# A change to a kernel

A Trainium2 kernel in raw Bass. Each change is traced through the code before it is run; then its result is given, and at the end why.

## The inputs

From the reference program:

~~~python
kernel_name = 'mk_cond_resid_d4_seqx_r4_9d0153'
~~~

The reference program's inputs, by name, type and shape:

~~~text
x: float32 [32, 64, 1024]
itok_B_78_3631: int32 [32]
itok_B_0_15: int32 [32]
itok_B_1_14: int32 [32]
itok_B_2_6: int32 [32]
L0_cond_log_dt: float32 [64]
L0_cond_C: float32 [64, 64, 2]
L0_cond_log_A_real: float32 [64, 64]
L0_cond_A_imag: float32 [64, 64]
L0_cond_D: float32 [64]
L1_cond_weight: float32 [16, 1024, 1024]
L2_cond_weight: float32 [16, 1024, 1024]
L3_cond_W_gate: float32 [2752, 1024]
L3_cond_W_up: float32 [2752, 1024]
L3_cond_W_down: float32 [1024, 2752]
L3_cond_A_gate: float32 [1, 16, 16, 1024]
L3_cond_B_gate: float32 [1, 16, 2752, 16]
L3_cond_A_up: float32 [1, 16, 16, 1024]
L3_cond_B_up: float32 [1, 16, 2752, 16]
L3_cond_A_down: float32 [1, 16, 16, 2752]
L3_cond_B_down: float32 [1, 16, 1024, 16]
~~~

## The kernel

This version passes the check below. Parts that the changes do not touch are left out, as marked.

~~~python
import math
from contextlib import ExitStack
import concourse.bass as bass
from concourse import mybir
F32 = mybir.dt.float32
F32R = mybir.dt.float32r
I32 = mybir.dt.int32
ALU = mybir.AluOpType
ACT = mybir.ActivationFunctionType
P = 128
B, H, L = 32, 64, 1024
LT = L // P
ROWS = B * H
NS = 64
KB = 32
KPAD = P + L
# ... lines 17 to 23 stand in the diff
NPICK = 16
STEPS = (B + NPICK) // 2
SPARE = 3
ROOM = STEPS + 2
assert STEPS % 2 == 0 and ROOM <= B
FF = 2752
FT = -(-FF // P)
F0 = 12
F1 = FT - F0
TILE = 512
NTILE = ROWS // TILE
TB = TILE // H
R = 16
NPAN = 2 + 2 * F0 + 1 + LT + 2 * F1 + 1 + LT
RAW = 4
PANB = 12
AD0 = 2 + 2 * F0
GU1 = AD0 + 1 + LT
AD1 = GU1 + 2 * F1
# ... lines 43 to 48 stand in the diff
PI = float.fromhex("0x1.921fb4p+1")
TWO_PI = 2 * math.pi
TWO_PI_1 = 6.28125
TWO_PI_2 = round((TWO_PI - TWO_PI_1) * 2 ** 19) / 2 ** 19
# ... lines 53 to 56 left out
def build(nc, ins, out):
    with ExitStack() as ctx:
        sem = lambda name: ctx.enter_context(nc.semaphore(name))
        def sb(stack, name, shape, dt=F32):
            return stack.enter_context(nc.sbuf_tensor(name, shape, dt))
        kpad = nc.dram_tensor("kpad", [H, KPAD], F32).ap()
        lora_a = nc.dram_tensor("picked_a", [NTILE, 2, P, TB, LT * R], F32).ap()
        lora_ad = nc.dram_tensor("picked_ad", [NTILE, P, TB, FT * R], F32).ap()
        lora_b = nc.dram_tensor("picked_b", [NTILE, 2 * FT, P, P], F32).ap()
        lora_bd = nc.dram_tensor("picked_bd", [NTILE, LT, P, P], F32).ap()
# ... lines 67 to 81 stand in the diff
            lenf = sb(s, "lenf", [P, B])
            lpos = sb(s, "lpos", [P, LT])
            lmask = sb(s, "lmask", [P, LT, B])
            kk = sb(s, "kk", [P, 2 * KB])
            quarter = sb(s, "quarter", [P, 4])
            ex = sb(s, "ex", [P, 12, H])
            exi = sb(s, "exi", [P, 2, H], I32)
            dta = sb(s, "dta", [P, 2, H])
            ct = sb(s, "ct", [P, 2, H])
            ang = sb(s, "ang", [P, CH, 2 * KB])
            turn = sb(s, "turn", [P, CH, 2 * KB])
            mag = sb(s, "mag", [P, CH, 2 * KB])
            red = sb(s, "red", [P, CH, 2 * KB])
            red2 = sb(s, "red2", [P, CH, KB])
            sin1 = sb(s, "sin1", [P, CH, 2 * KB])
            sin2 = sb(s, "sin2", [P, CH, KB])
            ge = sb(s, "ge", [P, CH, 2 * KB])
            ksb = sb(s, "ksb", [KB, CH, KB])
            zrow = sb(s, "zrow", [H, P])
            masked = sb(s, "masked", [P, 2, 2, LT, B])
            picki = sb(s, "picki", [2, B], I32)
            tri = sb(s, "tri", [2, B, B])
            seqs = sb(s, "seqs", [2, B])
# ... lines 105 to 132 stand in the diff
        consts = sem("consts")
        zero_set = sem("zero_set")
        zero_out = sem("zero_out")
# ... lines 136 to 138 left out
        u_in = [sem(f"u_in{i}") for i in range(2)]
# ... lines 140 to 148 left out
        k_out = sem("k_out")
        conv_done = sem("conv_done")
        conv_free = sem("conv_free")
        x1_done = sem("x1_done")
        w_in = [sem(f"w_in{i}") for i in range(WC)]
        table_ready = sem("table_ready")
        ident_set = sem("ident_set")
        mask_set = sem("mask_set")
        w_hi = sem("w_hi")
        w_lo = sem("w_lo")
# ... lines 159 to 163 left out
        step_added = sem("step_added")
        lora_out = sem("lora_out")
        raw_in = [sem(f"raw_in{i}") for i in range(RAW)]
        hi_ready = sem("hi_ready")
        lo_ready = sem("lo_ready")
        panel_done = sem("panel_done")
        rows_done = sem("rows_done")
        xh_ready = sem("xh_ready")
        xl_ready = sem("xl_ready")
# ... lines 173 to 177 left out
        act_ready = sem("act_ready")
        d_added = sem("d_added")
        y_out = sem("y_out")
        block = ctx.enter_context(nc.Block())
        PAIRS = H // 2
# ... lines 183 to 185 left out
            return ps[:, i, :]
        @block.sync
        def _(sp):
# ... lines 189 to 227 stand in the diff
                count = sp.value_load(turns[layer:layer + 1, 0:1], min_val=B // 4, max_val=STEPS // 2)
                with sp.Fori(0, count) as it:
                    for half in range(2):
                        pick = sp.value_load(table[layer:layer + 1, 0, bass.ds(it * 2 + half, 1)],
                                             min_val=0, max_val=NPICK - 1)
                        for c in range(WC):
# ... lines 234 to 240 stand in the diff
            def room(count):
                sp.wait_ge(lo_ready, count + 1)
            def load_adapter(n, count, t, k):
                room(count)
                load(n, count, lora_a[bass.ds(t, 1), k].rearrange("t p b w -> (t p) (b w)"))
            def load_down_adapter(n, t, first, tiles):
                room(t * NPAN + n)
                sp.dma_start(raw[:, n % RAW, 0:TB * tiles * R].rearrange("p (b w) -> p b w", b=TB),
                             lora_ad[bass.ds(t, 1), :, :, first * R:(first + tiles) * R]
                             .rearrange("t p b w -> (t p) b w")).then_inc(raw_in[n % RAW], 32)
            def load_gate_up(n, t, j, pan):
                room(t * NPAN + j * 4 + n)
# ... lines 253 to 260 stand in the diff
                for k in range(2):
                    load_gate_up(2 + k, t, 0, k)
                with sp.Fori(0, F0 // 2 - 1) as j:
# ... lines 264 to 268 left out
                for o in range(LT):
                    room(t * NPAN + (AD0 + 1 + o))
                    load(AD0 + 1 + o, 0, ins["wd0"][o])
                for k in range(2):
                    load_gate_up(GU1 + k, t, 0, 2 * F0 + k)
                with sp.Fori(0, F1 // 2 - 1) as j:
                    for k in range(4):
                        load_gate_up(GU1 + 2 + k, t, j, j * 4 + (2 * F0 + 2 + k))
                for k in range(2):
                    load_gate_up(AD1 - 2 + k, t, 0, 2 * FT - 2 + k)
                load_down_adapter(AD1, t, F0, F1)
                for o in range(LT):
                    room(t * NPAN + (AD1 + 1 + o))
# ... lines 282 to 287 stand in the diff
        def _(pool):
            pool.memset(zrow[:], 0.0).then_inc(zero_set, 1)
            pool.iota(kk[:, 0:KB], pattern=[[1, KB]], base=0, channel_multiplier=0,
                      allow_small_or_imprecise_dtypes=True).then_inc(consts, 1)
            pool.iota(kk[:, KB:2 * KB], pattern=[[KB, KB]], base=0, channel_multiplier=0,
                      allow_small_or_imprecise_dtypes=True).then_inc(consts, 1)
            pool.iota(lpos[:], pattern=[[P, LT]], base=0, channel_multiplier=1,
# ... lines 295 to 302 left out
            pool.iota(seqs[:], pattern=[[1, B]], base=0, channel_multiplier=0,
                      allow_small_or_imprecise_dtypes=True).then_inc(consts, 1)
            pool.iota(steps[:], pattern=[[1, ROOM]], base=0, channel_multiplier=0,
                      allow_small_or_imprecise_dtypes=True).then_inc(consts, 1)
            for k in range(2):
                pool.iota(spare[:, k].rearrange("l (t u) -> l t u", u=2), pattern=[[0, ROOM // 2], [2 - k, 2]],
                          base=B, channel_multiplier=0,
                          allow_small_or_imprecise_dtypes=True).then_inc(consts, 1)
            pool.memset(X[:, B:B + SPARE], 0.0).then_inc(consts, 1)
# ... lines 312 to 322 stand in the diff
                    pool.dma_start(lora_ad[tile, :, b].rearrange("t p w -> (t p) w"),
                                   ins["lora_ad"][one].rearrange("a p w -> (a p) w")).then_inc(lora_out, 16)
                    pool.dma_start(lora_b[tile, :, b * R:(b + 1) * R].rearrange("t a r w -> (t a) (r w)"),
# ... lines 326 to 331 stand in the diff
            pool.affine_select(out=ident[:], in_=ident[:], compare_op=ALU.not_equal, fill=1.0, base=0,
                               pattern=[[-1, P]], channel_multiplier=1).then_inc(ident_set, 1)
            pool.wait_ge(rows_done, 1)
            pool.memset(lora_mask, 0.5).then_inc(mask_set, 1)
            pool.wait_ge(mask_set, 1)
            pool.affine_select(out=lora_mask, in_=lora_mask, compare_op=ALU.is_ge, fill=0.0, base=0,
                               pattern=[[-R, TB], [0, H]], channel_multiplier=1).then_inc(mask_set, 1)
# ... lines 339 to 349 stand in the diff
            nc.scalar.activation(ex[:, 8:10], ex[:, 8:10], ACT.Sin).then_inc(half_sin, 1)
            def sines(c):
                act.wait_ge(mag_arg, c + 1)
                nc.scalar.activation(mag[:], mag[:], ACT.Exp).then_inc(exp_done, 1)
                act.wait_ge(sin_arg, c + 1)
                nc.scalar.activation(sin1[:], red[:], ACT.Sin).then_inc(sin_done, 1)
                nc.scalar.activation(sin2[:], red2[:], ACT.Sin).then_inc(sin_done, 1)
            def kernel_out(c):
                act.wait_ge(kmm_done, c + 1)
                if not isinstance(c, int) or c > 0:
                    act.wait_ge(k_out, c * 16)
                nc.scalar.activation(ksb[:], ps[0:KB, KBANK, :].rearrange("a (c b) -> a c b", c=CH),
                                     ACT.Copy).then_inc(k_copied, 1)
                act.wait_ge(k_ready, c + 1)
                dst = kpad[bass.ds(c * CH, CH), P:KPAD].rearrange("c (a b) -> a c b", a=KB)
                act.dma_start(dst, ksb[:]).then_inc(k_out, 16)
            sines(0)
            kernel_out(0)
            with act.Fori(1, NCHUNK) as c:
                sines(c)
                kernel_out(c)
            def cut_chunk(g, c):
                act.wait_ge(w_in[c], (g + 1) * 16)
                act.wait_ge(chunk_done, g * WC + (c + 1))
                nc.scalar.activation(wh[:, c], W[:, c], ACT.Copy).then_inc(w_hi, 1)
            def copy_product(g, half, o):
                act.wait_ge(chunk_done, g * WC + (2 * o + 2 + WC))
                nc.scalar.activation(prod[:, half, o * WN:(o + 1) * WN], bank(2 * half + o),
                                     ACT.Copy).then_inc(prod_copied, 1)
            def step_rows_hi(s, half, added):
                seqs = [act.value_load(table[layer:layer + 1, 1 + k, bass.ds(s, 1)],
                                       min_val=0, max_val=B + SPARE - 1) for k in range(2)]
                act.wait_ge(step_added, added)
                for k, seq in enumerate(seqs):
                    nc.scalar.activation(rh[:, half, :, k * H:(k + 1) * H],
                                         X[:, bass.ds(seq, 1)].rearrange("p a l h -> p (a l) h"),
                                         ACT.Copy).then_inc(rows_hi, 1)
            def picked_turn(it, base, first):
                for half in range(2):
                    s = it * 2 + half
                    g = base + s
                    lag = not (first and half == 0)
                    cut_chunk(g, 0)
# ... lines 393 to 401 stand in the diff
            base = 0
            for layer in range(2):
                count = act.value_load(turns[layer:layer + 1, 0:1], min_val=B // 4, max_val=STEPS // 2)
                step_rows_hi(0, 0, base + 2)
                picked_turn(0, base, True)
                with act.Fori(1, count) as it:
                    picked_turn(it, base, False)
                base = base + count * 2
                copy_product(base - 1, 1, 0)
                copy_product(base - 1, 1, 1)
            def come(n, t, j=0):
                act.wait_ge(raw_in[n % RAW], (t * (NPAN // RAW) + j + (n // RAW + 1)) * 32)
                act.wait_ge(panel_done, t * NPAN + j * 4 + (n + 1))
            def cut(n, blocks, t, j=0):
                come(n, t, j)
                nc.scalar.activation(ph[:, n % 2, 0:blocks * P], raw[:, n % RAW, 0:blocks * P],
                                     ACT.Copy).then_inc(hi_ready, 1)
            def cut_adapter(n, blocks, t):
                come(n, t)
                nc.scalar.activation(
                    ph[:, n % 2, 0:blocks * P].rearrange("p (k b r) -> p b k r", b=TB, r=R),
# ... lines 423 to 437 stand in the diff
                cut(3, LT + 1, t)
                with act.Fori(0, F0 // 2 - 1) as j:
                    for k in range(2):
# ... lines 441 to 453 left out
                with act.Fori(0, F1 // 2 - 1) as j:
# ... lines 455 to 465 left out
                cut_rows((t + 1) % NTILE)
# ... lines 467 to 471 left out
        def _(dve):
            V = nc.vector
            linked = [0]
            def link(ins, before=0):
                linked[0] += 1
                ins.then_inc(dve_link, 1)
                dve.wait_ge(dve_link, before + linked[0])
            def round_turns(t, before=0):
                link(V.tensor_scalar_add(t, t, MAGIC), before)
                link(V.tensor_scalar_add(t, t, -MAGIC), before)
# ... lines 482 to 488 left out
                for d in (5040, 720, 120, 24, 6, 2, 1):
                    link(V.scalar_tensor_tensor(out=q, in0=q, scalar=1 / d, in1=r, op0=ALU.add, op1=ALU.mult))
                link(V.tensor_scalar(two, n, 127.0, float(2 ** 23), ALU.add, ALU.mult))
# ... lines 492 to 497 stand in the diff
            two = exi[:, 0:2].bitcast(F32)
            expm1_of(par[:, 0:2], ex[:, 0:2], ex[:, 2:4], ex[:, 4:6], exi[:, 0:2])
            tt(ex[:, 6:8], ex[:, 4:6], two, ALU.mult)
            tt(ex[:, 6:8], ex[:, 6:8], two, ALU.add)
            link(V.tensor_scalar(ex[:, 6], ex[:, 6], -1.0, None, ALU.mult))
            ar, dt, ai = ex[:, 6], ex[:, 7], par[:, 2]
            tt(dta[:, 0], ar, dt, ALU.mult)
            tt(dta[:, 1], ai, dt, ALU.mult)
            expm1_of(dta[:, 0], ex[:, 0], ex[:, 1], ex[:, 2], exi[:, 0])
            one = exi[:, 0].bitcast(F32)
            tt(ex[:, 2], ex[:, 2], one, ALU.mult)
            link(V.scalar_tensor_tensor(out=ex[:, 3], in0=one, scalar=-1.0, in1=ex[:, 2],
# ... lines 510 to 561 left out
            def quarter_turns(c, before=0):
# ... lines 563 to 566 left out
                link(V.scalar_tensor_tensor(out=red2[:], in0=r, scalar=PI / 2, in1=turn[:, :, 0:KB],
                                            op0=ALU.add, op1=ALU.add), before)
                V.tensor_scalar(red2[:], red2[:], PI, -PI, ALU.min, ALU.max).then_inc(sin_arg, 1)
            def powers(c, before=0):
                dve.wait_ge(exp_done, c + 1)
                dve.wait_ge(sin_done, c * 2 + 2)
                if not isinstance(c, int):
# ... lines 574 to 577 left out
                tt(sin2[:], sin2[:], mag[:, :, KB:2 * KB], ALU.mult, before)
                V.tensor_tensor(out=sin1[:, :, KB:2 * KB], in0=sin1[:, :, KB:2 * KB],
                                in1=over_k(ct[:, 0], c, KB), op=ALU.mult)
                tt(sin2[:], sin2[:], over_k(ct[:, 1], c, KB), ALU.mult, before)
                V.tensor_tensor(out=ge[:, :, KB:2 * KB], in0=sin1[:, :, KB:2 * KB], in1=sin2[:],
                                op=ALU.add).then_inc(ge_ready, 1)
            def add_d(c):
                dve.wait_ge(k_copied, c + 1)
                V.tensor_tensor(out=ksb[0:1, :, 0:1], in0=ksb[0:1, :, 0:1],
                                in1=drow[0:1, bass.ds(c * CH, CH)].unsqueeze(2), op=ALU.add).then_inc(k_ready, 1)
            def add_conv(c, i):
                q = c * (CH // 2) + i
                dve.wait_ge(conv_done, q + 1)
                mi = masked[:, i % 2].rearrange("p e l b -> p e (l b)")
                V.tensor_tensor(out=mi, in0=bank(i % CONVB).rearrange("p (e w) -> p e w", e=2),
# ... lines 593 to 607 stand in the diff
            pick, rank, floor, odd, even, step = (pk[:, i] for i in range(6))
            link(V.tensor_copy(pick, picki[:]))
            tt(pair[:], of_b(pick), over_b(pick, B), ALU.is_equal)
            tt(pair[:], pair[:], tri[:], ALU.mult)
            link(V.reduce_sum(rank, pair[:], axis=mybir.AxisListType.X))
            link(V.tensor_scalar(floor, rank, 0.5, -0.25, ALU.mult, ALU.add))
            round_turns(floor)
            link(V.scalar_tensor_tensor(out=odd, in0=floor, scalar=-2.0, in1=rank, op0=ALU.mult, op1=ALU.add))
            link(V.tensor_scalar(even, odd, -1.0, 1.0, ALU.mult, ALU.add))
            tt(pair[:], of_b(pick), over_b(pick, B), ALU.is_gt)
            tt(pair[:], pair[:], over_b(even, B), ALU.mult)
            link(V.reduce_sum(step, pair[:], axis=mybir.AxisListType.X))
            tt(step, step, floor, ALU.add)
            link(V.reduce_max(found[:, 0, 0:1], step, axis=mybir.AxisListType.X))
# ... lines 622 to 636 stand in the diff
            V.tensor_copy(table[:], found[:, 2:5]).then_inc(table_ready, 1)
            setup_links = linked[0]
            with dve.Fori(0, NCHUNK - 1) as c:
                linked[0] = setup_links
                before = c * CHUNK_LINKS
                add_conv(c, 0)
                phases(c + 1, before)
                add_conv(c, 1)
                add_conv(c, 2)
                quarter_turns(c + 1, before)
                add_conv(c, 3)
                powers(c + 1, before)
# ... lines 649 to 651 left out
                add_conv(c, 6)
                add_conv(c, 7)
                assert linked[0] - setup_links == CHUNK_LINKS
# ... lines 655 to 662 stand in the diff
                V.tensor_tensor(out=wl[:, c], in0=W[:, c], in1=wh[:, c].bitcast(F32),
                                op=ALU.subtract).then_inc(w_lo, 1)
            def place(s, k):
                return dve.value_load(table[layer:layer + 1, 1 + k, bass.ds(s, 1)],
                                      min_val=0, max_val=B + SPARE - 1)
            def step_rows_lo(s, g, half):
                for k in range(2):
                    seq = place(s, k)
                    dve.wait_ge(rows_hi, (g + layer) * 2 + (k + 1))
                    mine = slice(k * H, (k + 1) * H)
                    V.tensor_tensor(out=rl[:, half, :, mine],
                                    in0=X[:, bass.ds(seq, 1)].rearrange("p a l h -> p (a l) h"),
                                    in1=rh[:, half, :, mine].bitcast(F32), op=ALU.subtract).then_inc(rows_cut, 1)
            def add_step(s, g):
                for k in range(2):
                    seq = place(s, k)
                    dve.wait_ge(turned, g + 1)
                    rows = X[:, bass.ds(seq, 1)].rearrange("p a l h -> p (a l) h")
                    ins_ = V.tensor_tensor(out=rows, in0=ps[:, TURN:TURN + 2].rearrange(
                        "p c (l w) -> p (c l) w", w=2 * H)[:, :, k * H:(k + 1) * H], in1=rows, op=ALU.add)
                ins_.then_inc(step_added, 1)
            dve.wait_ge(table_ready, 1)
            base = 0
            for layer in range(2):
                count = dve.value_load(turns[layer:layer + 1, 0:1], min_val=B // 4, max_val=STEPS // 2)
                step_rows_lo(0, base, 0)
                for half in range(2):
                    for c in range(WC):
                        cut_chunk(base + half, c)
                    if half == 1:
                        add_step(0, base)
                    step_rows_lo(half + 1, base + (half + 1), 1 - half)
                with dve.Fori(1, count) as it:
                    for half in range(2):
                        s = it * 2 + half
                        for c in range(WC):
                            cut_chunk(base + s, c)
                        add_step(s - 1, base + s - 1)
                        step_rows_lo(s + 1, base + s + 1, 1 - half)
# ... lines 702 to 709 stand in the diff
                V.tensor_tensor(out=pl[:, n % 2, 0:blocks * P], in0=raw[:, n % RAW, 0:blocks * P],
                                in1=ph[:, n % 2, 0:blocks * P].bitcast(F32),
                                op=ALU.subtract).then_inc(lo_ready, 1)
            def cut_adapter(n, blocks, t):
                dve.wait_ge(hi_ready, t * NPAN + (n + 1))
                way = dict(b=TB, r=R)
                V.tensor_tensor(
                    out=pl[:, n % 2, 0:blocks * P].rearrange("p (k b r) -> p b k r", **way),
                    in0=raw[:, n % RAW, 0:blocks * P].rearrange("p (b k r) -> p b k r", **way),
# ... lines 719 to 729 stand in the diff
                V.tensor_tensor(out=part, in0=prod, in1=mask, op=ALU.mult)
                V.tensor_tensor(out=tmh[:, k], in0=prod, in1=mask, op=ALU.mult).then_inc(th_ready, 1)
                dve.wait_ge(th_ready, t * 3 + (count + 1))
                V.tensor_tensor(out=tml[:, k], in0=part, in1=tmh[:, k].bitcast(F32),
                                op=ALU.subtract).then_inc(t_ready, 1)
            def hidden(pair, at, n, t, j=0):
                count, two_ = t * FT + j * 2 + (pair + 1), pair % 2
                dve.wait_ge(panel_done, t * NPAN + j * 4 + (n + 3))
                dve.wait_ge(sig_ready, count)
                V.tensor_tensor(out=hid[two_], in0=hid[two_], in1=bank(GATE[two_]),
                                op=ALU.mult).then_inc(silu_ready, 1)
                dve.wait_ge(silu_ready, count)
                one = bass.ds(j * 2 + at, 1) if not isinstance(j, int) else slice(at, at + 1)
                hi, lo = acth[:, one].rearrange("p a w -> p (a w)"), actl[:, one].rearrange("p a w -> p (a w)")
                V.tensor_tensor(out=hi, in0=hid[two_], in1=bank(GATE[two_] + 1), op=ALU.mult)
                V.tensor_tensor(out=hid[two_], in0=hid[two_], in1=bank(GATE[two_] + 1),
                                op=ALU.mult).then_inc(hid_ready, 1)
                dve.wait_ge(hid_ready, count)
                V.tensor_tensor(out=lo, in0=hid[two_], in1=hi.bitcast(F32),
                                op=ALU.subtract).then_inc(act_ready, 1)
            def down(o, n, t):
# ... lines 751 to 760 stand in the diff
                cut(3, LT + 1, t)
                adapter(1, 1, 1, BANK_AD, t)
                with dve.Fori(0, F0 // 2 - 1) as j:
# ... lines 764 to 781 left out
                with dve.Fori(0, F1 // 2 - 1) as j:
# ... lines 783 to 794 left out
                cut_rows((t + 1) % NTILE, t + 2)
# ... lines 796 to 802 left out
        def _(pe):
            mm = nc.tensor.matmul
            def kernels(c):
                pe.wait_ge(ge_ready, c + 1)
                if not isinstance(c, int):
                    pe.wait_ge(k_copied, c)
                for h in range(CH):
                    last = mm(ps[0:KB, KBANK, h * KB:(h + 1) * KB], lhsT=ge[:, h, KB:2 * KB],
                              rhs=ge[:, h, 0:KB], start=True, stop=True)
                last.then_inc(kmm_done, 1)
# ... lines 813 to 825 stand in the diff
                                      lhsT=tile[:, d * P:(d + 1) * P], rhs=rows[:, 0:n],
                                      start=d == 0, stop=d == LT - 1)
                    last.then_inc(conv_done, 1)
            kernels(0)
            with pe.Fori(0, NCHUNK - 1) as c:
# ... lines 831 to 835 left out
            for g in range(4):
                convolve(NCHUNK - 1, g)
            def chunk(g, half, c):
                pe.wait_ge(w_lo, g * WC + (c + 1 + WC))
                to = bank(2 * half + c // 2)
                for k in range(WK):
                    at = (c % 2) * WK + k
                    first, end = at == 0, at == LT - 1
                    mm(to, lhsT=rh[:, half, at], rhs=wh[:, c, k], start=first, stop=False)
                    mm(to, lhsT=rh[:, half, at], rhs=wl[:, c, k], start=False, stop=False)
                    last = mm(to, lhsT=rl[:, half, at], rhs=wh[:, c, k], start=False, stop=end)
                last.then_inc(chunk_done, 1)
            def turn_product(g, half):
                pe.wait_ge(prod_copied, g * 2 + 2)
                pe.wait_ge(step_added, g + 2)
                for o in range(LT):
                    last = nc.tensor.transpose(ps[:, TURN + o // 4, (o % 4) * P:(o % 4 + 1) * P],
                                               prod[:, half, o * P:(o + 1) * P], ident[:])
                last.then_inc(turned, 1)
            def picked_turn(it, base, first):
                for half in range(2):
# ... lines 857 to 865 stand in the diff
            pe.wait_ge(table_ready, 1)
            base = 0
            for layer in range(2):
                count = pe.value_load(turns[layer:layer + 1, 0:1], min_val=B // 4, max_val=STEPS // 2)
                picked_turn(0, base, True)
                with pe.Fori(1, count) as it:
# ... lines 872 to 885 stand in the diff
                    mm(bank(bk), lhsT=wh, rhs=ml, start=False, stop=False)
                    last = mm(bank(bk), lhsT=wl, rhs=mh, start=False, stop=end)
                last.then_inc(panel_done, 1)
            def gate_up(pair, n, t, j=0):
                for k in range(2):
# ... lines 891 to 898 stand in the diff
                        gate_up(k, 2 + 2 * k, t, j)
                done = lambda k: t * FT + (k + 1)
                panel(AD0, BANK_AD, F0, acth, actl, t, stop=False,
                      ready={0: done(F0 - 3), F0 - 2: done(F0 - 2), F0 - 1: done(F0 - 1)})
                for o in range(LT):
                    panel(AD0 + 1 + o, DOWN[o % 3], F0, acth, actl, t)
                with pe.Fori(0, F1 // 2) as j:
                    for k in range(2):
                        gate_up(k, GU1 + 2 * k, t, j)
                panel(AD1, BANK_AD, F1, acth, actl, t, start=False,
                      ready={0: done(FT - 3), F1 - 2: done(FT - 2), F1 - 1: done(FT - 1)})
                for o in range(LT):
                    panel(AD1 + 1 + o, DOWN[o % 3], F1, acth, actl, t,
                          extra=((tmh[:, 0], tml[:, 0]), (t_ready, t * 3 + 3)))
def kernel(**inputs):
    import numpy as np
# ... lines 915 to 922 stand in the diff
    picked = lambda w: w.reshape(NPICK, 2, WN, 2, WK, P).transpose(0, 1, 3, 5, 4, 2).reshape(
        NPICK, WC, P, WK, WN)
    pad = FT * P - FF
    tiles = lambda w: np.pad(w, ((0, pad), (0, 0))).reshape(FT, P, LT, P).transpose(0, 3, 2, 1)
    wgu = np.stack([tiles(f["L3_W_gate"]), tiles(f["L3_W_up"])], axis=1).reshape(2 * FT, P, LT * P)
    wd = np.pad(f["L3_W_down"], ((0, 0), (0, pad))).reshape(LT, P, FT, P).transpose(0, 3, 2, 1)
    la = lambda a: a[0].reshape(16, R, LT, P).transpose(0, 3, 2, 1).reshape(16, P, LT * R)
    lad = np.pad(f["L3_A_down"][0], ((0, 0), (0, 0), (0, pad))).reshape(16, R, FT, P)
    lb = lambda b: np.pad(b[0], ((0, 0), (0, pad), (0, 0))).reshape(16, FT, P, R).transpose(0, 1, 3, 2)
    arrays = {
        "u": u,
        "urev": u[::-1],
        "params": np.concatenate([params, params]),
        "D": f["L0_D"].reshape(1, H),
        "length": f["itok_B_78_3631"].reshape(1, B),
        "ids": np.concatenate([f["itok_B_0_15"], f["itok_B_1_14"], f["itok_B_2_6"]]).reshape(1, 3 * B),
# ... lines 939 to 941 left out
        "wd0": wd[:, :, :F0].reshape(LT, P, F0 * P),
        "wd1": wd[:, :, F0:].reshape(LT, P, F1 * P),
        "lora_a": np.stack([la(f["L3_A_gate"]), la(f["L3_A_up"])], axis=1),
        "lora_ad": lad.transpose(0, 3, 2, 1).reshape(16, P, FT * R),
        "lora_b": np.stack([lb(f["L3_B_gate"]), lb(f["L3_B_up"])], axis=2).reshape(16, 2 * FT, R, P),
        "lora_bd": f["L3_B_down"][0].reshape(16, LT, P, R).transpose(0, 1, 3, 2),
# ... lines 948 to 950 left out
    ins = {k: nc.dram_tensor("in_" + k, v.shape, mybir.dt.from_np(v.dtype), kind="ExternalInput").ap()
# ... lines 952 to 957 left out
~~~

## The check

Each version is built for the chip and then run in the instruction-level simulator with its race detector on. The run must end, and the outputs must be finite and agree with the reference within bounds. A version can fail by a data race, a semaphore race, a deadlock, NaN or inf, wrong values, a read of memory that it has not written, or a refusal by the build. The simulator fills memory that was never written with NaN and refuses most reads of bytes that still belong to an earlier tile. The race detector takes semaphore waits and drains, with what follows from them, as order. Queue order serves between TensorE's matmuls and transposes, except in the row-tile case below; on another engine it does not order a compute instruction's write after an earlier compute instruction's read, whatever the distance. It also counts as data races, when nothing orders them, two engines on one PSUM bank and 32-partition quadrant, reads included; two matmuls from different row tiles of one tiling mode into one bank and quadrant; and two Pool instructions in which different Q7 cores both read or both write the same 16 partitions, the cores being counted from each operand's start partition. A wait on an engine's compute instruction covers its earlier compute instructions. Most reads of SBUF or PSUM bytes last written under another tensor's name are refused, padding included.

## Change 1, to the kernel above

~~~diff
--- before.py
+++ after.py
@@ -17,7 +17,6 @@
 CH = 16
 NCHUNK = H // CH
 TG = 4
-UG = 8
 WC = 4
 WK = LT // 2
 WN = L // 2
@@ -43,6 +42,7 @@
 GATE = (0, 2)
 DOWN = (4, 5, 7)
 BANK_A, BANK_AD = 7, 6
+GATHERED = TB * 5 * 16
 TURN = 4
 CHUNK_LINKS = 13
 assert NPAN % RAW == 0 and F0 % 2 == 0 and F1 % 2 == 0
@@ -67,15 +67,16 @@
         X = sb(ctx, "X", [P, B + SPARE, LT, H])
         hid = [X[:, B + k].rearrange("p l h -> p (l h)") for k in range(2)]
         lora_mask = X[:, B + 2].rearrange("p l h -> p (l h)").rearrange("p (b h) -> p b h", h=H)
+        region = nc.sbuf_base
+        REGION = 100 * 1024
         early = ExitStack()
-        ids = sb(early, "ids", [1, 3 * B], I32)
         table = sb(early, "table", [2, 3, ROOM], I32)
         turns = sb(early, "turns", [2, 1], I32)
         tick = sb(early, "tick", [1, 8])
         with ExitStack() as s:
             toep = sb(s, "toep", [P, 2, TG, L])
-            u = sb(s, "u", [P, 2, UG, LT, B])
-            urev = sb(s, "urev", [P, 2, UG, LT, B])
+            u = sb(s, "u", [P, 2, TG, LT, B])
+            urev = sb(s, "urev", [P, 2, TG, LT, B])
             par = sb(s, "par", [P, 5, H])
             drow = sb(s, "drow", [1, H])
             leni = sb(s, "leni", [P, B], I32)
@@ -105,28 +106,32 @@
             steps = sb(s, "steps", [2, ROOM])
             spare = sb(s, "spare", [2, 2, ROOM])
             pk = sb(s, "pk", [2, 6, B])
-            pair = sb(s, "pair", [2, B, B])
-            hit = sb(s, "hit", [2, 2, ROOM, B])
+            pair = red[0:2].rearrange("l c k -> l (c k)").rearrange("l (a b) -> l a b", b=B)
+            hit = [t[0:2].rearrange("l c k -> l (c k)")[:, 0:ROOM * B].rearrange("l (a b) -> l a b", b=B)
+                   for t in (ang, turn)]
+            assert nc.sbuf_base <= region + REGION
             found = sb(s, "found", [2, 5, ROOM])
         with ExitStack() as s:
-            W = sb(s, "W", [P, WC, WK, WN])
+            ident = sb(s, "ident", [P, P])
             wh = sb(s, "wh", [P, WC, WK, WN], F32R)
             wl = sb(s, "wl", [P, WC, WK, WN], F32R)
             rh = sb(s, "rh", [P, 2, LT, 2 * H], F32R)
             rl = sb(s, "rl", [P, 2, LT, 2 * H], F32R)
             prod = sb(s, "prod", [2 * H, 2, L])
-            ident = sb(s, "ident", [P, P])
+            sb(s, "gap", [P, (region + REGION - nc.sbuf_base) // 4])
+            W = sb(s, "W", [P, WC, WK, WN])
         early.close()
         with ExitStack() as s:
+            tmh = sb(s, "tmh", [P, 2, TILE], F32R)
+            tml = sb(s, "tml", [P, 2, TILE], F32R)
+            ph = sb(s, "ph", [P, 2, PANB * P], F32R)
             xh = sb(s, "xh", [P, LT, TILE], F32R)
             xl = sb(s, "xl", [P, LT, TILE], F32R)
             acth = sb(s, "acth", [P, F0, TILE], F32R)
             actl = sb(s, "actl", [P, F0, TILE], F32R)
+            assert nc.sbuf_base == region + REGION
             raw = sb(s, "raw", [P, RAW, PANB * P])
-            ph = sb(s, "ph", [P, 2, PANB * P], F32R)
             pl = sb(s, "pl", [P, 2, PANB * P], F32R)
-            tmh = sb(s, "tmh", [P, 2, TILE], F32R)
-            tml = sb(s, "tml", [P, 2, TILE], F32R)
         ps = ctx.enter_context(nc.psum_tensor("ps", [P, 8, 512], F32))
         par_in = sem("par_in")
         ids_in = sem("ids_in")
@@ -189,39 +194,39 @@
             sp.dma_start(par[:], ins["params"]).then_inc(par_in, 16)
             sp.dma_start(drow[:], ins["D"]).then_inc(par_in, 16)
             sp.dma_start(leni[:], ins["length"].to_broadcast([P, B])).then_inc(par_in, 16)
-            sp.dma_start(ids[:], ins["ids"]).then_inc(ids_in, 16)
             sp.dma_start(picki[:], ins["ids"][:, 0:2 * B].rearrange("o (l b) -> (o l) b", l=2)
                          ).then_inc(ids_in, 16)
             sp.wait_ge(zero_set, 1)
             sp.dma_start(kpad[:, 0:P], zrow[:]).then_inc(zero_out, 16)
             def load_inputs(g, i):
-                sp.dma_start(u[:, i], ins["u"][:, bass.ds(g * UG, UG)]).then_inc(u_in[i], 16)
-                sp.dma_start(urev[:, i], ins["urev"][:, bass.ds(g * UG, UG)]).then_inc(u_in[i], 16)
+                chans = bass.ds(g * TG, TG)
+                sp.dma_start(urev[:, i], ins["urev"][:, chans]).then_inc(u_in[i], 16)
+                sp.dma_start(u[:, i], ins["u"][:, chans]).then_inc(u_in[i], 16)
             def load_toeplitz(g, i):
                 base = kpad[bass.ds(g * TG, TG), 1:1 + L]
-                dims = [[1, P], [KPAD, TG], [1, L]]
-                src = bass.AP(tensor=base.tensor, offset=base.offset, ap=dims)
+                src = bass.AP(tensor=base.tensor, offset=base.offset, ap=[[1, P], [KPAD, TG], [1, L]])
                 sp.dma_start(toep[:, i], src).then_inc(toep_in[i], 16)
+            def reload(c, k):
+                g = c * (CH // TG) + k
+                sp.wait_ge(x1_done, (g - 1) * (TG // 2))
+                load_inputs(g, k % 2)
+                sp.wait_ge(conv_done, (g - 1) * (TG // 2))
+                if k == CH // TG:
+                    sp.wait_ge(k_out, c * 16 + 32)
+                load_toeplitz(g, k % 2)
             load_inputs(0, 0)
             load_inputs(1, 1)
             sp.wait_ge(zero_out, 16)
-            for i in range(2):
-                sp.wait_ge(k_out, 16)
-                load_toeplitz(i, i)
+            sp.wait_ge(k_out, 16)
+            load_toeplitz(0, 0)
+            load_toeplitz(1, 1)
             with sp.Fori(0, NCHUNK - 1) as c:
-                for i in range(2):
-                    sp.wait_ge(conv_done, c * (CH // 2) + (i + 1) * (TG // 2))
-                    load_toeplitz(c * 4 + 2 + i, i)
-                for i in range(2):
-                    sp.wait_ge(x1_done, c * (CH // 2) + (i + 1) * (UG // 2))
-                    load_inputs(c * 2 + 2 + i, i)
-                    sp.wait_ge(conv_done, c * (CH // 2) + (i + 3) * (TG // 2))
-                    if i == 0:
-                        sp.wait_ge(k_out, c * 16 + 32)
-                    load_toeplitz(c * 4 + 4 + i, i)
-            for i in range(2):
-                sp.wait_ge(conv_done, (NCHUNK - 1) * (CH // 2) + (i + 1) * (TG // 2))
-                load_toeplitz(4 * NCHUNK - 2 + i, i)
+                reload(c, 2)
+                reload(c, 3)
+                reload(c, 4)
+                reload(c, 5)
+            reload(NCHUNK - 1, 2)
+            reload(NCHUNK - 1, 3)
             sp.wait_ge(table_ready, 1)
             before = 0
             for layer, w in enumerate((ins["w1"], ins["w2"])):
@@ -234,7 +239,7 @@
                             sp.wait_ge(w_lo, (it * 2 + (before + half)) * WC + (c + 1))
                             sp.dma_start(W[:, c], w[bass.ds(pick, 1), c].rearrange("a p i o -> (a p) i o")
                                          ).then_inc(w_in[c], 16)
-                before = count * 2
+                before = before + count * 2
             def load(n, count, src, at=0, incs=32):
                 width = src.shape[-1]
                 sp.dma_start(raw[:, n % RAW, at:at + width], src).then_inc(raw_in[n % RAW], incs)
@@ -253,8 +258,8 @@
                 load(n, 0, ins["wgu"][bass.ds(pan, 1)].rearrange("a p w -> (a p) w"), incs=16)
                 load(n, 0, lora_b[bass.ds(t, 1), bass.ds(pan, 1)].rearrange("t a p w -> (t a p) w"),
                      at=LT * P, incs=16)
-            sp.wait_ge(lora_out, NTILE * TB * 16 * 5)
-            sp.wait_ge(rows_done, 1)
+            sp.wait_ge(w_lo, before * WC + WC)
+            sp.wait_ge(lora_out, GATHERED)
             load_adapter(0, 0, 0, 0)
             load_adapter(1, 1, 0, 1)
             with sp.Fori(0, NTILE) as t:
@@ -282,6 +287,7 @@
                     load(AD1 + 1 + o, 0, ins["wd1"][o], incs=16)
                     load(AD1 + 1 + o, 0, lora_bd[bass.ds(t, 1), o].rearrange("t p w -> (t p) w"),
                          at=F1 * P, incs=16)
+                sp.wait_ge(lora_out, ((t + 1) % NTILE + 1) * GATHERED)
                 for k in range(2):
                     load_adapter(NPAN + k, t * NPAN + (NPAN + k), (t + 1) % NTILE, k)
         @block.gpsimd
@@ -312,11 +318,12 @@
             pool.wait_ge(consts, 15)
             pool.affine_select(out=tri[:], in_=tri[:], compare_op=ALU.is_ge, fill=0.0, base=-1,
                                pattern=[[1, B], [-1, B]], channel_multiplier=0).then_inc(consts, 1)
-            pool.wait_ge(ids_in, 32)
-            with pool.Fori(0, NTILE) as t:
+            def gather(t):
+                tile = bass.ds(t, 1)
                 for b in range(TB):
-                    pick = pool.value_load(ids[0:1, bass.ds(t * TB + (2 * B + b), 1)], min_val=0, max_val=15)
-                    one, tile = bass.ds(pick, 1), bass.ds(t, 1)
+                    pick = pool.value_load(ins["ids"][0:1, bass.ds(t * TB + (2 * B + b), 1)],
+                                           min_val=0, max_val=NPICK - 1)
+                    one = bass.ds(pick, 1)
                     for k in range(2):
                         pool.dma_start(lora_a[tile, k, :, b].rearrange("t p w -> (t p) w"),
                                        ins["lora_a"][one, k].rearrange("a p w -> (a p) w")).then_inc(lora_out, 16)
@@ -326,6 +333,13 @@
                                    ins["lora_b"][one].rearrange("a n r w -> (a n) (r w)")).then_inc(lora_out, 16)
                     pool.dma_start(lora_bd[tile, :, b * R:(b + 1) * R].rearrange("t a r w -> (t a) (r w)"),
                                    ins["lora_bd"][one].rearrange("a n r w -> (a n) (r w)")).then_inc(lora_out, 16)
+            def store(t):
+                for k in range(2):
+                    pool.wait_ge(d_added, t * (2 * LT) + (LT + (k + 1) * LT // 2))
+                    mine = slice(k * LT // 2, (k + 1) * LT // 2)
+                    pool.dma_start(out[bass.ds(t, 1), :, :, mine].rearrange("t p b l h -> (t p) b l h"),
+                                   X[:, bass.ds(t * TB, TB), mine]).then_inc(y_out, 16)
+            gather(0)
             pool.wait_ge(step_added, 2)
             pool.memset(ident[:], 0.0).then_inc(ident_set, 1)
             pool.wait_ge(ident_set, 1)
@@ -339,11 +353,12 @@
             pool.wait_ge(mask_set, 2)
             pool.affine_select(out=lora_mask, in_=lora_mask, compare_op=ALU.is_ge, fill=0.0, base=R - 1,
                                pattern=[[R, TB], [0, H]], channel_multiplier=-1).then_inc(mask_set, 1)
-            with pool.Fori(0, NTILE) as t:
-                pool.wait_ge(d_added, t * (2 * LT) + 2 * LT)
-                pool.dma_start(out[bass.ds(t, 1)].rearrange("t p b l h -> (t p) b l h"),
-                               X[:, bass.ds(t * TB, TB)]).then_inc(y_out, 16)
-            pool.wait_ge(y_out, 16 * NTILE)
+            with pool.Fori(0, NTILE - 1) as t:
+                gather(t + 1)
+                store(t)
+            store(NTILE - 1)
+            pool.wait_ge(lora_out, NTILE * GATHERED)
+            pool.wait_ge(y_out, 32 * NTILE)
         @block.scalar
         def _(act):
             act.wait_ge(half_arg, 1)
@@ -393,9 +408,9 @@
                     if lag:
                         copy_product(g - 1, 1 - half, 0)
                     cut_chunk(g, 1)
-                    cut_chunk(g, 2)
                     if lag:
                         copy_product(g - 1, 1 - half, 1)
+                    cut_chunk(g, 2)
                     cut_chunk(g, 3)
                     step_rows_hi(s + 1, 1 - half, g + 2)
             act.wait_ge(table_ready, 1)
@@ -423,15 +438,16 @@
                     raw[:, n % RAW, 0:blocks * P].rearrange("p (b k r) -> p b k r", b=TB, r=R),
                     ACT.Copy).then_inc(hi_ready, 1)
             def cut_rows(t):
-                nc.scalar.activation(xh[:].rearrange("p l (b h) -> p b l h", h=H),
-                                     X[:, bass.ds(t * TB, TB)], ACT.Copy).then_inc(xh_ready, 1)
+                for mine in (slice(0, LT // 2), slice(LT // 2, LT)):
+                    nc.scalar.activation(xh[:, mine].rearrange("p l (b h) -> p b l h", h=H),
+                                         X[:, bass.ds(t * TB, TB), mine], ACT.Copy).then_inc(xh_ready, 1)
             def sigmoid(pair, n, t, j=0):
                 act.wait_ge(panel_done, t * NPAN + j * 4 + (n + 3))
                 nc.scalar.activation(hid[pair % 2], bank(GATE[pair % 2]),
                                      ACT.Sigmoid).then_inc(sig_ready, 1)
-            act.wait_ge(rows_done, 1)
             cut_adapter(0, LT, 0)
             cut_adapter(1, LT, 0)
+            act.wait_ge(step_added, base + 2)
             cut_rows(0)
             with act.Fori(0, NTILE) as t:
                 cut(2, LT + 1, t)
@@ -492,6 +508,7 @@
             def tt(out_, a, b, op, before=0):
                 link(V.tensor_tensor(out=out_, in0=a, in1=b, op=op), before)
             V.memset(tick[:, 0:1], 0.0).then_inc(conv_free, CONVB)
+            V.memset(tick[:, 1:2], 0.0).then_inc(w_lo, WC)
             link(V.memset(ex[:], 0.0))
             dve.wait_ge(par_in, 48)
             dve.wait_ge(consts, 9)
@@ -593,15 +610,15 @@
                                 in1=lmask[:].rearrange("p l b -> p (l b)").unsqueeze(1)
                                 .to_broadcast([P, 2, LT * B]), op=ALU.mult).then_inc(conv_free, 1)
                 dve.wait_ge(conv_free, q + (CONVB + 1))
-                chan = 2 * (i % (UG // 2))
+                group, chan = i // (TG // 2) % 2, 2 * (i % (TG // 2))
                 V.tensor_tensor(out=X[:, 0:B].rearrange("p b l h -> p h l b")[:, bass.ds(c * CH + 2 * i, 2)],
-                                in0=masked[:, i % 2], in1=u[:, i // (UG // 2), chan:chan + 2],
+                                in0=masked[:, i % 2], in1=u[:, group, chan:chan + 2],
                                 op=ALU.add).then_inc(x1_done, 1)
             phases(0)
             quarter_turns(0)
             powers(0)
             add_d(0)
-            dve.wait_ge(ids_in, 32)
+            dve.wait_ge(ids_in, 16)
             dve.wait_ge(consts, 16)
             over_b = lambda a, n: a.unsqueeze(1).to_broadcast([2, n, B])
             of_b = lambda a: a.unsqueeze(2).to_broadcast([2, B, B])
@@ -622,15 +639,16 @@
             link(V.tensor_scalar(found[:, 0, 0:1], found[:, 0, 0:1], 0.5, 0.75, ALU.mult, ALU.add))
             round_turns(found[:, 0, 0:1])
             link(V.tensor_copy(turns[:], found[:, 0, 0:1]))
-            tt(hit[:, 1], over_b(step, ROOM), steps[:].unsqueeze(2).to_broadcast([2, ROOM, B]), ALU.is_equal)
-            tt(hit[:, 0], hit[:, 1], over_b(even, ROOM), ALU.mult)
-            tt(hit[:, 1], hit[:, 1], over_b(odd, ROOM), ALU.mult)
-            link(V.reduce_sum(found[:, 0:2], hit[:], axis=mybir.AxisListType.X))
-            tt(pair[:, 0:ROOM], hit[:, 0], over_b(pick, ROOM), ALU.mult)
+            tt(hit[1], over_b(step, ROOM), steps[:].unsqueeze(2).to_broadcast([2, ROOM, B]), ALU.is_equal)
+            tt(hit[0], hit[1], over_b(even, ROOM), ALU.mult)
+            tt(hit[1], hit[1], over_b(odd, ROOM), ALU.mult)
+            for k in range(2):
+                link(V.reduce_sum(found[:, k], hit[k], axis=mybir.AxisListType.X))
+            tt(pair[:, 0:ROOM], hit[0], over_b(pick, ROOM), ALU.mult)
             link(V.reduce_sum(found[:, 2], pair[:, 0:ROOM], axis=mybir.AxisListType.X))
             for k in range(2):
-                tt(hit[:, k], hit[:, k], over_b(seqs[:], ROOM), ALU.mult)
-            link(V.reduce_sum(found[:, 3:5], hit[:], axis=mybir.AxisListType.X))
+                tt(hit[k], hit[k], over_b(seqs[:], ROOM), ALU.mult)
+                link(V.reduce_sum(found[:, 3 + k], hit[k], axis=mybir.AxisListType.X))
             link(V.tensor_scalar(found[:, 0:2], found[:, 0:2], -1.0, 1.0, ALU.mult, ALU.add))
             tt(found[:, 0:2], found[:, 0:2], spare[:], ALU.mult)
             tt(found[:, 3:5], found[:, 3:5], found[:, 0:2], ALU.add)
@@ -655,8 +673,9 @@
             for i in range(CH // 2):
                 add_conv(NCHUNK - 1, i)
             dve.wait_ge(x1_done, PAIRS)
-            V.memset(tick[:, 1:2], 0.0).then_inc(w_lo, WC)
             V.memset(tick[:, 2:3], 0.0).then_inc(chunk_done, WC)
+            V.memset(tick[:, 4:5], 0.0).then_inc(panel_done, 2)
+            V.memset(tick[:, 5:6], 0.0).then_inc(lo_ready, RAW)
             V.memset(tick[:, 3:4], 0.0).then_inc(step_added, 2)
             def cut_chunk(g, c):
                 dve.wait_ge(w_hi, g * WC + (c + 1))
@@ -702,8 +721,6 @@
                 base = base + count * 2
                 add_step(count * 2 - 1, base - 1)
             dve.wait_ge(step_added, base + 2)
-            V.memset(tick[:, 4:5], 0.0).then_inc(panel_done, 2)
-            V.memset(tick[:, 5:6], 0.0).then_inc(lo_ready, RAW)
             V.memset(tick[:, 6:7], 0.0).then_inc(rows_done, 1)
             def cut(n, blocks, t, j=0):
                 dve.wait_ge(hi_ready, t * NPAN + j * 4 + (n + 1))
@@ -719,11 +736,14 @@
                     in1=ph[:, n % 2, 0:blocks * P].bitcast(F32).rearrange("p (k b r) -> p b k r", **way),
                     op=ALU.subtract).then_inc(lo_ready, 1)
             def cut_rows(t, count):
-                dve.wait_ge(xh_ready, count)
                 way = dict(h=H)
-                V.tensor_tensor(out=xl[:].rearrange("p l (b h) -> p b l h", **way), in0=X[:, bass.ds(t * TB, TB)],
-                                in1=xh[:].bitcast(F32).rearrange("p l (b h) -> p b l h", **way),
-                                op=ALU.subtract).then_inc(xl_ready, 1)
+                for k in range(2):
+                    dve.wait_ge(xh_ready, count * 2 + (k - 1))
+                    mine = slice(k * LT // 2, (k + 1) * LT // 2)
+                    V.tensor_tensor(out=xl[:, mine].rearrange("p l (b h) -> p b l h", **way),
+                                    in0=X[:, bass.ds(t * TB, TB), mine],
+                                    in1=xh[:, mine].bitcast(F32).rearrange("p l (b h) -> p b l h", **way),
+                                    op=ALU.subtract).then_inc(xl_ready, 1)
             def adapter(k, count, n, bk, t):
                 dve.wait_ge(panel_done, t * NPAN + (n + 3))
                 mask, prod, part = lora_mask.rearrange("p b h -> p (b h)"), bank(bk), hid[count % 2]
@@ -751,10 +771,10 @@
                 dve.wait_ge(panel_done, t * NPAN + (n + 3))
                 rows = X[:, bass.ds(t * TB, TB), o]
                 V.tensor_tensor(out=rows, in0=bank(DOWN[o % 3]).rearrange("p (b h) -> p b h", h=H), in1=rows, op=ALU.add).then_inc(d_added, 1)
-            dve.wait_ge(mask_set, 3)
             cut_adapter(0, LT, 0)
             cut_adapter(1, LT, 0)
             cut_rows(0, 1)
+            dve.wait_ge(mask_set, 3)
             with dve.Fori(0, NTILE) as t:
                 cut(2, LT + 1, t)
                 adapter(0, 0, 0, BANK_A, t)
@@ -813,13 +833,13 @@
             def convolve(c, g):
                 half = g // 2
                 pe.wait_ge(toep_in[g % 2], (c * 2 + (half + 1)) * 16)
-                pe.wait_ge(u_in[half], (c + 1) * 32)
+                pe.wait_ge(u_in[g % 2], (c * 2 + (half + 1)) * 32)
                 for i in range(2):
                     pair = 2 * g + i
                     pe.wait_ge(conv_free, c * (CH // 2) + (pair + 1))
                     for e in range(2):
                         tile = toep[:, g % 2, 2 * i + e]
-                        rows = urev[:, half, (pair % 4) * 2 + e].rearrange("p l b -> p (l b)")
+                        rows = urev[:, g % 2, 2 * i + e].rearrange("p l b -> p (l b)")
                         for d in range(LT):
                             n = (LT - d) * B
                             last = mm(ps[:, pair % CONVB, (e + 1) * LT * B - n:(e + 1) * LT * B],
@@ -857,9 +877,9 @@
                     g = base + it * 2 + half
                     pe.wait_ge(rows_cut, (g + layer) * 2 + 2)
                     chunk(g, half, 0)
-                    chunk(g, half, 1)
                     if not (first and half == 0):
                         turn_product(g - 1, 1 - half)
+                    chunk(g, half, 1)
                     chunk(g, half, 2)
                     chunk(g, half, 3)
             pe.wait_ge(ident_set, 2)
@@ -872,14 +892,14 @@
                     picked_turn(it, base, False)
                 base = base + count * 2
                 turn_product(base - 1, 1)
-            def panel(n, bk, blocks, hi, lo, t, j=0, start=True, stop=True, extra=None, ready=None):
+            def panel(n, bk, blocks, hi, lo, t, j=0, start=True, stop=True, extra=None, ready=None, sem=act_ready):
                 pe.wait_ge(lo_ready, t * NPAN + j * 4 + (n + RAW + 1))
                 moving = [(hi[:, k], lo[:, k]) for k in range(blocks)] + ([extra[0]] if extra else [])
                 for k, (mh, ml) in enumerate(moving):
                     if extra and k == blocks:
                         pe.wait_ge(*extra[1])
                     if ready and k in ready:
-                        pe.wait_ge(act_ready, ready[k])
+                        pe.wait_ge(sem, ready[k])
                     wh, wl = ph[:, n % 2, k * P:(k + 1) * P], pl[:, n % 2, k * P:(k + 1) * P]
                     first, end = start and k == 0, stop and k == len(moving) - 1
                     mm(bank(bk), lhsT=wh, rhs=mh, start=first, stop=False)
@@ -891,8 +911,7 @@
                     panel(n + k, GATE[pair % 2] + k, LT, xh, xl, t, j,
                           extra=((tmh[:, k], tml[:, k]), (t_ready, t * 3 + (k + 1))))
             with pe.Fori(0, NTILE) as t:
-                pe.wait_ge(xl_ready, t + 1)
-                panel(0, BANK_A, LT, xh, xl, t)
+                panel(0, BANK_A, LT, xh, xl, t, ready={0: t * 2 + 1, LT // 2: t * 2 + 2}, sem=xl_ready)
                 panel(1, BANK_AD, LT, xh, xl, t)
                 with pe.Fori(0, F0 // 2) as j:
                     for k in range(2):
@@ -915,8 +934,7 @@
     import concourse.bacc as bacc
     from concourse.bass_utils import run_bass_kernel_spmd
     f = {k.replace("_cond", ""): np.asarray(v) for k, v in inputs.items()}
-    x = f["x"].reshape(B, H, LT, P)
-    u = x.transpose(3, 1, 2, 0)
+    u = f["x"].reshape(B, H, LT, P).transpose(3, 1, 2, 0)
     state = [f["L0_log_A_real"].T, np.broadcast_to(f["L0_log_dt"][None, :], (NS, H)), f["L0_A_imag"].T,
              f["L0_C"][:, :, 0].T, f["L0_C"][:, :, 1].T]
     params = np.stack(state, axis=1)
~~~

### Trace

1. The diff, in order:
   - UG goes. GATHERED = TB*5*16 = 8*5*16 = 640.
   - SBUF: `ids` dropped; u and urev shrink to TG; `pair` and `hit` become views of red, ang and turn; W moves behind a `gap`; the last stack is reordered around region + REGION.
   - sync: urev/u/toep reloads by `reload(c, k)`; `before` accumulates; raw loads gated by w_lo and `lora_out >= 640`, then a per-tile lora_out wait.
   - Pool: `gather(t)` reads ids from DRAM; `store(t)` in two halves; gathers spread through the tile loop.
   - ACT: copy_product moved, cut_rows halved, rows_done wait replaced by step_added.
   - DVE: early w_lo, panel_done and lo_ready seeds; u indexing; table code; xl halves; mask_set wait moved.
   - PE: u_in index, earlier turn_product, xl_ready waits inside panel 0. Host: x reshape merged.

2. Space. X is 35*8*64*4 = 71,680 bytes. Last stack: tmh 4,096 + tml 4,096 + ph 12,288 + xh 16,384 + xl 16,384 + acth 24,576 + actl 24,576 = 102,400, exactly REGION, so the equality assert holds. Then raw 24,576 and pl 12,288: 71,680 + 102,400 + 36,864 = 210,944, under about 212,800. Middle stack: about 350 early, ident 512, wh and wl 65,536, rh, rl and prod 24,576, about 90,980; the gap is positive and W ends at 206,848. Setup stack: about 98,000 before `found`, within the assert; `found` adds 520. It fits.

3. Does W's earlier load hit live setup bytes? W starts at region + 102,400, past everything in setup. The w_lo seed of 4 lets `w_lo >= 1..4` pass for g = 0, and `table_ready` guards the pick. Nothing is overlapped.

4. u/urev/toep. reload(0,2): g=2, slot 0, waits x1_done 2, meaning pairs 0 and 1 of group 0 are finished. reload(0,4): x1_done 6 and k_out 32, chunk 1's kernel. Groups run 2..5, 6..9, 10..13, then 14 and 15. PE waits `u_in[g % 2] >= (c*2 + half + 1)*32`: for group 2, 64, two loads of slot 0. The load of g+2 is issued only after g was consumed, so the count has one meaning. add_conv's i=2 takes slot 1, chan 0, and i=4 slot 0. Indices agree.

5. Views: red (1,024 words) is pair 32*32; ang and turn hold 26*32 = 832. powers(0) waits `sin_done >= 2` before pair is written, so ACT's Sin has finished with red. The table code's later accesses are linked DVE instructions, and the tensor name stays the same. Clean on the printed lines.

6. Moved turn_product. For g, PE waits prod_copied 2g. ACT's second copy comes after cut_chunk(g,1), which needs chunk_done 4g+2, i.e. step g-1, chunk 1. Its copy needs 4g+4, step g-1 complete. `step_added >= g+1` is add_step(g-2), done in the previous turn. No cycle.

7. Does raw or ph overwrite live W or wh? SP waits `w_lo >= before*4 + 4`, the full total, so all W reads are over before raw is written. ACT's last copy_product waits chunk_done (base-1)*4+8 = base*4+4, all chunks, before ph covers wh. xh also waits `step_added >= base + 2`. xl follows xh_ready, and tmh over table, ident and tick follows panel_done and mask_set. pl over W[:,3] follows hi_ready, reached through raw_in from SP's w_lo wait. Each overlap is chained.

8. Halves. xh_ready waits for count 1 are 1 and 2; for t=1's rows (count 2), 3 and 4. PE waits xl_ready t*2+1 at k=0 and t*2+2 at k=4. store(0) waits d_added 12 and 16; twelve means the second round finished o=0..3, the slice stored first. t=3 gives 60 and 64. y_out totals 8*16 = 128 = 32*4.

9. Is ids legal as a DRAM value_load? Its input bytes are initialized and indices end at 95 of 96. The Trainium skill does not say whether this load form is allowed, so only a small build risk remains.

10. The gathers. `gather(t)` issues 5 DMAs per b, 40 in all, each incrementing the single `lora_out` by 16. The earlier version waited once for the sum of all tiles. Now SP waits `sp.wait_ge(lora_out, GATHERED)`, 640, out of a final 2,560. Can increments of gather(1) reach it? Pool issues gather(0), waits step_added 2, ident_set, rows_done 1 and the mask_set values, then enters the loop and issues gather(1). None of these waits is on lora_out, and none follows from SP passing its 640 wait: rows_done comes from DVE after `step_added >= base + 2`, which needs the picked turns only, not raw. So SP's wait and gather(1)'s issue are unordered.

11. Does queue order close this? All are Pool DMAs. The Trainium skill's page on DMA bandwidth and descriptors says the 16 engines finish independently and that two DMAs in flight sharing one semaphore let a later one's early engine increments fill the earlier one's count. A value of 640 may be 639 from gather(0) plus one from gather(1), with part of tile 0's gather not landed. No line closes it.

12. The next trip: SP waits 1,280 at the end of t=0. gather(2) is issued after store(0)'s d_added 16. Only t=2's 2,560 is the full sum. The following `load_adapter` and panel loads read lora_a, lora_b and lora_ad in DRAM on the strength of these counts. At t=3 the wait is for 640, already past.

13. Deadlock by the gathers: gather(2) needs d_added 16 only, and SP's 1,920 wait at t=1 follows it; no circle.

14. Weighing: space, overlaps, counts and the moved products close. The fault left is lora_out's partial wait for 640, which increments from different unordered gathers can meet. Typical timing may give right values, but the ordering is missing on every schedule. The data race behind it, DRAM reads of picked_a, has the same cause; the semaphore mixture is met first. The forecast is a semaphore race.

Verdict before the run: it fails with a semaphore race (chance of passing: 17 in 100).

### Result

The version failed with a semaphore race.

~~~text
SemaphoreRace: Pool (I-1188) increments semaphore 139:lora_out from 640 to 656 and is not ordered after SP (I-423)'s wait for it >= 640, which can be met by Pool (I-855) (incremented it to 16), Pool (I-860) (incremented it to 32), Pool (I-865) (incremented it to 48), Pool (I-870) (incremented it to 64), Pool (I-875) (incremented it to 80), Pool (I-893) (incremented it to 96), Pool (I-898) (incremented it to 112), Pool (I-903) (incremented it to 128), Pool (I-908) (incremented it to 144), Pool (I-913) (incremented it to 160), Pool (I-931) (incremented it to 176), Pool (I-936) (incremented it to 192), Pool (I-941) (incremented it to 208), Pool (I-946) (incremented it to 224), Pool (I-951) (incremented it to 240), Pool (I-969) (incremented it to 256), Pool (I-974) (incremented it to 272), Pool (I-979) (incremented it to 288), Pool (I-984) (incremented it to 304), Pool (I-989) (incremented i
~~~

## Trying a fix

Step 10 found it: Pool's (I-1188), incrementing `lora_out` from 640 to 656, is the uncounted gather of the next tile, and SP's (I-423) is the wait for 640. The message is cut inside its list of counted increments. A repair must order each later gather after the increments already counted; one Pool wait in the loop does so for every tile.

~~~diff
--- before.py
+++ after.py
@@ -355,4 +355,5 @@
                                pattern=[[R, TB], [0, H]], channel_multiplier=-1).then_inc(mask_set, 1)
             with pool.Fori(0, NTILE - 1) as t:
+                pool.wait_ge(lora_out, (t + 1) * GATHERED)
                 gather(t + 1)
                 store(t)
~~~

Pool now waits for 640, 1,280 and 1,920 before gathers 1, 2 and 3, so every uncounted increment follows those that SP's wait counted, the repeated 640 at t=3 included. Each Pool wait needs only gathers already issued, so it adds no circle. Spreading and half stores stay. The main risk is a hidden fault in the reordered memory or the left-out tile-loop lines; the printed chains close. Chance of passing: 82 in 100.

The patched version passed the check.

The run confirms the one added wait: Pool holds `gather(t + 1)` until 640, 1,280 or 1,920 is reached, so uncounted increments follow the counted ones. It does not test the order on hardware, since the patched version was not run on a chip. The patch cures the fault. It takes one of the ways to cure it: the statement that a repair must order the later gathers after the counted increments was too strict, since ordering them after SP's wait would also be safe. It gives up the overlap of one tile's gather DMAs with the next tile's; the spread gathers, half stores and early loads stay.

## Why change 1 failed

The rule: an increment that a wait for at least a count did not count is safe when it is ordered after that wait, or after the increments that the wait counted. It races when it is ordered after neither and can fill the count in place of a counted one. Pool's queue order supplies neither, since issuing a DMA does not wait for an earlier one to land.

Before the change, SP waited once for the sum of all the tiles' gathers, so no increment was left uncounted.

On a chip SP could load gathered rows that have not landed. The Trainium skill's page on DMA bandwidth and descriptors says DMAs in flight that share a semaphore can fill each other's count, with stale data observed on trn2.

The trace in hindsight. The forecast before the run was right. Step 10 decided it, and step 11 gave the hardware consequence. The failing run stopped at the first threshold, 640, and the patched version orders the thresholds 1,280 and 1,920 of step 12 too. That version keeps the DRAM `value_load` of `ins["ids"]`, so the build doubt of step 9 is settled for the build and simulator. Steps 8 and 12 lean partly on left-out lines of the tile loop that likely call `down`.

To carry over. When one wait for the sum of all DMAs is split into partial waits on the same semaphore, check for each threshold that the DMAs beyond it are issued only after something that follows from the waiter having passed, or after a wait for the full count of the DMAs that the threshold is meant to cover.
